# A change to a kernel

A Trainium2 kernel in Tile for eight cores. Each change is traced through the code before it is run; then its result is given, and at the end why.

## The inputs

From the reference program:

~~~python
kernel_name = 'mk_rec_standalone_d1_rec_r8_0680d7'
_drawn_inputs = setup_float32
def setup_float32(seed: int=0):
    np.random.seed(seed)
    _w = jnp.asarray
    def _rec_inputs():
        import jax
        import jax.numpy as jnp
        _rk = jax.random.key(0)
        r_x = -0.000154849 + 1.00019 * jax.random.normal(jax.random.fold_in(_rk, 1), (2048, 40, 64), jnp.float32)
        return r_x
    r_x = _rec_inputs()
    def _L0_rec_setup():
        import jax, jax.numpy as jnp
        import numpy as np
        N_FEATURE = 40
        EMBED_DIM = 64
        HIDDEN = 64
        OUT_DIM = 1
        BATCH = 256
        _ROW, _COL = np.triu_indices(N_FEATURE, k=1)
        ROW = jnp.asarray(_ROW)
        COL = jnp.asarray(_COL)
        key = jax.random.key(0)
        ks = jax.random.split(key, 7)
        s_e = 1.0 / np.sqrt(EMBED_DIM)
        s_h = 1.0 / np.sqrt(HIDDEN)
        return {'x': jax.random.normal(ks[0], (BATCH, N_FEATURE, EMBED_DIM), jnp.float32), 'W1': jax.random.uniform(ks[1], (HIDDEN, EMBED_DIM), jnp.float32, -s_e, s_e), 'b1': jax.random.uniform(ks[2], (HIDDEN,), jnp.float32, -s_e, s_e), 'W2': jax.random.uniform(ks[3], (1, HIDDEN), jnp.float32, -s_h, s_h), 'b2': jax.random.uniform(ks[4], (1,), jnp.float32, -s_h, s_h), 'Wl': jax.random.uniform(ks[5], (OUT_DIM, EMBED_DIM), jnp.float32, -s_e, s_e), 'bl': jax.random.uniform(ks[6], (OUT_DIM,), jnp.float32, -s_e, s_e)}
    _L0_rec_all = _L0_rec_setup()
    _L0_rec_in = {k: v for k, v in _L0_rec_all.items() if k in ('W1', 'b1', 'W2', 'b2', 'Wl', 'bl')}
    del _L0_rec_all
    return {'r_x': r_x, 'L0_rec_W1': _L0_rec_in['W1'], 'L0_rec_b1': _L0_rec_in['b1'], 'L0_rec_W2': _L0_rec_in['W2'], 'L0_rec_b2': _L0_rec_in['b2'], 'L0_rec_Wl': _L0_rec_in['Wl'], 'L0_rec_bl': _L0_rec_in['bl']}
def setup_float32(seed=0):
    import zlib
    import numpy as np
    out = dict(_drawn_inputs(seed))
    spreads = {}
    factors = {}
    for name, (base, spread) in spreads.items():
        noise = np.random.default_rng([zlib.crc32(name.encode()), seed]).standard_normal(out[name].shape)
        drawn = base * np.exp(spread * noise) if base else spread * noise
        out[name] = jnp.asarray(drawn.astype(out[name].dtype))
    for name, factor in factors.items():
        out[name] = (out[name] * factor).astype(out[name].dtype)
    return out
def setup_inputs():
    return {k: jnp.asarray(v).astype(jnp.bfloat16) for k, v in setup_float32(0).items()}
~~~

## The kernel

This version passes the check below.

~~~python
from concourse import mybir
from concourse.masks import make_identity
AF = mybir.ActivationFunctionType
OP = mybir.AluOpType
BF = mybir.dt.bfloat16
F32 = mybir.dt.float32
ET = mybir.EngineType
AX = mybir.AxisListType
NF, E, H, NB = 40, 64, 64, 128
BLK = 8
TILE = 24
GROUPS = (32, 32, 22)
NG = len(GROUPS)
NGB = sum(GROUPS)
PIECES = ((0, 4), (4, 8), (8, 16), (16, 24), (24, 32), (32, 40))
XI = (range(0, 4), range(28, 36), range(36, 40))
PF = range(4, 28)
NH = 14
ND, NP = 7, 5
def input_shard_spec():
    return {"r_x": (("core_a", "core_b", "hbm"), None, None)}
def _streams():
    dve, pool = [], []
    for lo, hi in ((0, 8), (8, 16), (16, 24), (24, 32), (32, 40)):
        for i in XI[0]:
            j = max(lo, i + 1)
            dve.append((i, j, hi - j))
    inner = [(i, j) for i in XI[1] for j in range(i + 1, NF)]
    first = 42
    def runs(pairs):
        out = []
        for i, j in pairs:
            if out and out[-1][0] == i and out[-1][1] + out[-1][2] == j:
                out[-1][2] += 1
            else:
                out.append([i, j, 1])
        return [tuple(r) for r in out]
    dve += runs(inner[:first])
    dve += [(i, PF.start, len(PF)) for i in XI[1]]
    dve += runs(inner[first:])
    dve += runs([(i, j) for i in XI[2] for j in range(i + 1, NF)])
    dve += [(i, PF.start, len(PF)) for i in XI[2]]
    for lo, hi in ((4, 8), (8, 16), (16, 28)):
        for i in range(PF.start, hi - 1):
            j = max(lo, i + 1)
            pool.append((i, j, hi - j))
    seen = {frozenset((i, j)) for lst in (dve, pool) for i, j0, n in lst for j in range(j0, j0 + n)}
    assert len(seen) == sum(n for lst in (dve, pool) for _, _, n in lst) == NF * (NF - 1) // 2
    return dve, pool
def _cut(pieces, most):
    out, used = [], 0
    for i, j0, n in pieces:
        while n:
            m = min(n, TILE - used % TILE)
            if m > most:
                edge = BLK - used % BLK
                m = min(m, edge if 2 * edge > BLK else edge + BLK)
            out.append((used // TILE, used % TILE, i, j0, m))
            used, j0, n = used + m, j0 + m, n - m
    return out, used
def kernel(tc, ins, outs):
    nc = tc.nc
    x, out = ins["r_x"], outs[0]
    W1, b1, W2, Wl, bl = (ins["L0_rec_" + k] for k in ("W1", "b1", "W2", "Wl", "bl"))
    with (
        tc.sbuf_pool(name="const", bufs=1) as cp,
        tc.sbuf_pool(name="pr0", bufs=ND) as prd,
        tc.sbuf_pool(name="pr1", bufs=NP) as prp,
        tc.sbuf_pool(name="hid", bufs=NH) as hp,
        tc.sbuf_pool(name="small", bufs=2) as smp,
        tc.psum_pool(name="za", bufs=2) as zap,
        tc.psum_pool(name="zd", bufs=1) as zdp,
        tc.psum_pool(name="xi", bufs=1) as xip,
        tc.psum_pool(name="lg", bufs=1) as lgp,
        tc.manual_schedule(engines={ET.PE, ET.Activation, ET.DVE, ET.Pool}),
    ):
        xs = cp.tile([128, 2, NF, E], BF, name="xs")
        xv = x[:, :, :].rearrange("(h b) i e -> b h i e", b=NB)
        w1r = cp.tile([64, 2, E], BF, name="w1r")
        wc = cp.tile([128, 3], BF, name="wc")
        def column(eng, k, v):
            for r in range(2):
                eng.dma_start(out=wc[64 * r : 64 * r + 64, k : k + 1], in_=v.rearrange("(h f) -> h f", f=1))
        blh = cp.tile([128, 1], BF, name="blh")
        nc.gpsimd.dma_start(out=w1r[:], in_=W1[:, :].rearrange("h (o e) -> h o e", o=1).to_broadcast([64, 2, E]))
        column(nc.gpsimd, 0, b1[:])
        for lo, hi in PIECES:
            nc.sync.dma_start(out=xs[:, :, lo:hi, :], in_=xv[:, :, lo:hi, :])
        column(nc.sync, 1, W2[:, :].rearrange("o h -> (o h)"))
        column(nc.sync, 2, Wl[:, :].rearrange("o h -> (o h)"))
        idn = cp.tile([128, 128], BF, name="idn")
        make_identity(nc, idn[:])
        nc.gpsimd.dma_start(out=blh[:], in_=bl[:].rearrange("(h o) -> h o", o=1).to_broadcast([128, 1]))
        idf = cp.tile([128, 128], F32, name="idf")
        warm = cp.tile([128, 128], BF, name="warm")
        nc.vector.memset(warm[:], 0.0)
        act0 = cp.tile([1, 1], F32, name="act0")
        nc.vector.memset(act0[:], 0.0)
        nc.scalar.activation(act0[:], act0[:], AF.Exp)
        w2w = cp.tile([128, 63], BF, name="w2w")
        wlw = cp.tile([128, 63], BF, name="wlw")
        w2m = cp.tile([128, 64], BF, name="w2m")
        w2b = cp.tile([128, 2], BF, name="w2b")
        wlb = cp.tile([128, 2], BF, name="wlb")
        for t in (w2w, wlw, w2m, w2b, wlb):
            nc.vector.memset(t[:], 0.0)
        wz = zap.tile([128, 2, 512], F32, name="zt", tag="zt")
        wide = warm[:, 0:1].to_broadcast([128, 512])
        def warm_up(k):
            for _ in range(k):
                nc.tensor.matmul(wz[:, 0, :], warm[:], wide, start=True, stop=True)
        warm_up(5)
        xT = cp.tile([128, NF, NB], BF, name="xT")
        w1t = cp.tile([128, H], BF, name="w1t")
        b1f = cp.tile([128, 1], F32, name="b1f")
        nb1 = cp.tile([128, 1], F32, name="nb1")
        gm = cp.tile([128, 2, NG], F32, name="gm")
        gdn = cp.tile([128, 2, 2, NG], F32, name="gdn")
        dcut, npd = _cut(_streams()[0], 11)
        pcut, npp = _cut(_streams()[1], TILE)
        assert npd % BLK == 0
        last_d = -(-npd // BLK)
        NBLK = last_d + -(-npp // BLK)
        now = [0]
        free = {"pe": 2600, "act": 1700, "dve": 800, "pool": 4100}
        LAT = 150
        INF = 10**9
        trans = [INF] * len(PIECES)
        copied = [INF] * len(PIECES)
        src = {}
        feat = [INF] * NF
        st = dict(tp=0, w=0, wdone=INF, wprep=INF, xi=0, d=0, p=0, dtime=0, z=0, zdr=None, lg=0, lgfree=INF, tail=0, zdfree=INF, lgfill=0)
        xi_ready = INF
        xi_t = [None]
        prt = {}
        pr_free = {0: [0] * ND, 1: [0] * NP}
        left = {}
        ready = []
        za = []
        za_free = [INF, INF]
        zd = None
        h = {}
        blocks = []
        lg = {}
        sm_tasks = {"pe": [], "act": [], "dve": []}
        def arrive(k):
            return 1250 + 96 * PIECES[k][1] + 1000
        def copy_piece(k, eng):
            lo, hi = PIECES[k]
            (nc.vector.tensor_copy if eng == "dve" else nc.scalar.copy)(xT[:, lo:hi, :], src[k])
            d = (67 if eng == "dve" else 107) * (hi - lo) + 60
            copied[k] = now[0] + d + LAT
            for f in range(lo, hi):
                feat[f] = copied[k]
            if k == 5:
                st["zdfree"] = copied[k]
            if k == 4:
                st["lgfree"] = copied[k]
            return d
        def transpose_piece(k):
            lo, hi = PIECES[k]
            if k == 0:
                xi_t[0] = xip.tile([128, 8, NB], BF, name="xit", tag="xi")
                v = xi_t[0][:, 0 : hi - lo, :]
            elif k % 2:
                v = zdp.tile([128, 8, NB], BF, name="zx", tag="zd")[:, 0 : hi - lo, :]
            else:
                v = lgp.tile([128, 2, 8, NB], BF, name="lgx", tag="lg")[:, 0, 0 : hi - lo, :]
            src[k] = v
            fill(v, range(lo, hi))
            d = (hi - lo) * (107 if now[0] < 4000 else 54)
            if k == 1:
                warm_up(3)
                d += 3 * 427
            trans[k] = now[0] + (hi - lo) * 107 + LAT if k < 2 else now[0] + d + LAT
            return d
        def fill(v, fs):
            for q, f in enumerate(fs):
                for r in range(2):
                    nc.tensor.transpose(v[64 * r : 64 * r + 64, q, :], xs[:, r, f, :], idn[:], tile_position=(0, 64 * r))
        def weights_pe():
            wq = zap.tile([128, 2, 512], F32, name="zt", tag="zt")
            st["wp"] = wq[:].bitcast(BF)[:, 0, 0:64]
            nc.tensor.transpose(st["wp"], w1r[:].rearrange("h k e -> h (k e)"), idn[0:64, 0:64])
            st["wdone"] = now[0] + 110 + LAT
            return 110
        def weights_act():
            nc.scalar.copy(w1t[:], st["wp"])
            st["wprep"] = now[0] + 104 + LAT
            za_free[:] = [st["wprep"], st["wprep"]]
            sm_tasks["act"].append([4700, bias_act])
            sm_tasks["dve"].append([4700, bias_dve])
            return 104
        def bias_act():
            nc.scalar.copy(b1f[:], wc[:, 0:1])
            return 53
        def bias_dve():
            nc.vector.tensor_scalar(nb1[:], wc[:, 0:1], -1.0, 0.0, OP.mult, OP.add)
            return 69
        def weights_pool():
            nc.gpsimd.tensor_copy(idf[:], idn[:])
            nc.gpsimd.tensor_copy(w2w[:, 31:32], wc[:, 1:2])
            nc.gpsimd.tensor_copy(wlw[:, 31:32], wc[:, 2:3])
            nc.gpsimd.tensor_copy(w2m[:, 32:64], wc[:, 1:2].to_broadcast([128, 32]))
            for r in range(2):
                nc.gpsimd.tensor_copy(w2b[64 * r : 64 * r + 64, r : r + 1], wc[64 * r : 64 * r + 64, 1:2])
                nc.gpsimd.tensor_copy(wlb[64 * r : 64 * r + 64, r : r + 1], wc[64 * r : 64 * r + 64, 2:3])
            return 1000
        def product(w):
            cut, key = (dcut, "d") if w == 0 else (pcut, "p")
            k, off, i, j0, m = cut[st[key]]
            if (w, k) not in prt:
                prt[w, k] = (prp if w else prd).tile([128, TILE, NB], BF, name=f"pr{w}", tag=f"pr{w}")
                pr_free[w].pop(0)
                total = npp if w else npd
                left[w, k] = min(3, -(-(total - k * TILE) // BLK))
            t = prt[w, k]
            xj = xT[:, j0 : j0 + m, :]
            if w:
                nc.gpsimd.tensor_tensor(t[:, off : off + m, :], xT[:, i : i + 1, :].to_broadcast([128, m, NB]), xj, OP.mult)
                d = 142 + 243 * m
            else:
                s = i - XI[st["xi"]].start
                nc.vector.tensor_tensor(t[:, off : off + m, :], xi_t[0][:, s : s + 1, :].to_broadcast([128, m, NB]), xj, OP.mult)
                d = 69 + 67 * m
            st[key] += 1
            total = npp if w else npd
            a, b = k * TILE + off, k * TILE + off + m
            for blk in range(a // BLK, -(-total // BLK)):
                end = min(blk * BLK + BLK, total)
                if a < end <= b:
                    ready.append((now[0] + d + LAT, w, blk, end - blk * BLK))
                elif end > b:
                    break
            return d
        def product_ready(w):
            cut, key = (dcut, "d") if w == 0 else (pcut, "p")
            if st[key] >= len(cut):
                return INF
            k, off, i, j0, m = cut[st[key]]
            t = max(feat[j0 + m - 1], feat[j0])
            if w == 0:
                if i not in XI[st["xi"]]:
                    return INF
                t = max(t, xi_ready_box[0])
            else:
                t = max(t, feat[i])
            if (w, k) not in prt:
                if not pr_free[w]:
                    return INF
                t = max(t, pr_free[w][0])
            return t
        xi_ready_box = [INF]
        def view(w, blk):
            return prt[w, blk * BLK // TILE], blk * BLK % TILE
        def z_matmuls(dst, w, blk, size, rs):
            t, b = view(w, blk)
            m = size // 2
            for c in range(2):
                for hh in range(2):
                    for r in rs:
                        p = 64 * c + 32 * hh
                        nc.tensor.matmul(
                            dst(r)[p : p + 32, : m * NB], w1t[64 * r : 64 * r + 64, 32 * hh : 32 * hh + 32],
                            t[64 * r : 64 * r + 64, b + c * m : b + c * m + m, :].rearrange("p a b -> p (a b)"),
                            start=True, stop=True, tile_position=(64 * r, p))
        def take(full):
            for q, (tt, w, blk, size) in enumerate(ready):
                if tt <= now[0] and (size == BLK or not full):
                    return ready.pop(q)
            return None
        def z_act():
            za_free.pop(0)
            _, w, blk, size = take(False)
            n = len(blocks)
            blocks.append((w, blk, size, False))
            z = zap.tile([128, 2, 512], F32, name="zt", tag="zt")
            k = 2 if st["lgfree"] > now[0] and n > BLK and n < NGB else 1
            for _ in range(k):
                z_matmuls(lambda r: z[:, r, :], w, blk, size, (0, 1))
            za.append((now[0] + 250 * k + LAT, n, z))
            return 250 * k
        def relu_act():
            TR.append(now[0])
            _, n, z = za.pop(0)
            w, blk, size, _ = blocks[n]
            m = size // 2
            ht = hp.tile([128, 2, 4, NB], BF, name="h", tag="h")
            nc.scalar.activation(ht[:, :, :m, :].rearrange("p r a b -> p r (a b)"), z[:, :, : m * NB], AF.Relu, bias=b1f[:, 0:1])
            d = 145 + 107 * size
            h[n] = [ht, now[0] + d + LAT]
            za_free.append(now[0] + d + LAT)
            return d
        def z_dve():
            if st["zdr"] is None:
                _, w, blk, size = take(True)
                st["zdr"] = [len(blocks), 0]
                blocks.append((w, blk, size, True))
            n, r = st["zdr"]
            w, blk, size, _ = blocks[n]
            z = zdp.tile([128, 512], F32, name="zd", tag="zd")
            z_matmuls(lambda r: z[:], w, blk, size, (r,))
            st["zdfree"] = INF
            st["zdz"] = (now[0] + 250 + LAT, n, r, z)
            return 250
        def relu_dve():
            _, n, r, z = st.pop("zdz")
            if r == 0:
                h[n] = [hp.tile([128, 2, 4, NB], BF, name="h", tag="h"), INF]
            hv = h[n][0][:, r].rearrange("p a b -> p (a b)")
            if n < NGB:
                nc.vector.tensor_tensor(hv, z[:], nb1[:].to_broadcast([128, 512]), OP.max)
            else:
                nc.vector.tensor_scalar(hv, z[:], b1f[:, 0:1], 0.0, OP.add, OP.max)
            d = 600
            if r == 1:
                h[n][1] = now[0] + d + LAT
                st["zdr"] = None
            else:
                st["zdr"][1] = 1
            st["zdfree"] = now[0] + d + LAT
            return d
        def relu_dve_whole():
            _, n, z = za.pop(0)
            w, blk, size, _ = blocks[n]
            blocks[n] = (w, blk, size, True)
            m = size // 2
            ht = hp.tile([128, 2, 4, NB], BF, name="h", tag="h")
            hv, zv = ht[:, :, :m, :].rearrange("p r a b -> p r (a b)"), z[:, :, : m * NB]
            if n < NGB:
                nc.vector.tensor_tensor(hv, zv, nb1[:].rearrange("p (o f) -> p o f", o=1).to_broadcast([128, 2, m * NB]), OP.max)
            else:
                nc.vector.tensor_scalar(hv, zv, b1f[:, 0:1], 0.0, OP.add, OP.max)
            d = 130 + 133 * size
            h[n] = [ht, now[0] + d + LAT]
            za_free.append(now[0] + d + LAT)
            return d
        def hid_count():
            return len(h) + len(za)
        def lg_ready():
            n = st["lg"]
            if n >= len(blocks) or n not in h:
                return INF
            if n < NGB:
                return max(h[n][1], st["lgfree"])
            return max(h[n][1], st.get("lgrfree", INF))
        def used(n):
            w, blk, size, _ = blocks[n]
            k = blk * BLK // TILE
            left[w, k] -= 1
            if left[w, k] == 0:
                pr_free[w].append(now[0] + 250 + LAT)
        def lg_block():
            n = st["lg"]
            st["lg"] += 1
            w, blk, size, dv = blocks[n]
            t, b = view(w, blk)
            ht = h.pop(n)[0]
            m = size // 2
            if n >= NGB:
                a = lgr()
                for q in range(m):
                    for r in range(2):
                        s0 = (n - NGB) * BLK + 2 * q
                        nc.tensor.matmul(a[:, r, s0 : s0 + 2], ht[:, r, q, :], w2b[:], start=True, stop=True)
                return 27 * size
            g = 0
            while n >= sum(GROUPS[: g + 1]):
                g += 1
            size_g, first = GROUPS[g], sum(GROUPS[:g])
            if n == first:
                lg[g] = lgp.tile([128, 2, 512], F32, name="lgt", tag="lg")
                lg[g, 0] = lg[g, 1] = 0
            row = size_g - 1 - lg[g, 1] if dv else lg[g, 0]
            lg[g, int(dv)] += 1
            last = n == first + size_g - 1
            nd = lg[g, 1]
            a = lg[g]
            for u in range(2):
                for v in range(2):
                    nc.tensor.matmul(
                        a[32 * v : 32 * v + 32, u, :], w2w[64 * u : 64 * u + 64, 31 - row : 63 - row],
                        ht[64 * u : 64 * u + 64, v, :, :].rearrange("p a b -> p (a b)"),
                        start=n == first, stop=last and nd == 0, tile_position=(64 * u, 32 * v))
                    nc.tensor.matmul(
                        a[64 + 32 * v : 96 + 32 * v, u, :], wlw[64 * u : 64 * u + 64, 31 - row : 63 - row],
                        t[64 * u : 64 * u + 64, b + 4 * v : b + 4 * v + 4, :].rearrange("p a b -> p (a b)"),
                        start=n == first, stop=last, tile_position=(64 * u, 64 + 32 * v))
            used(n)
            d = 250
            if last:
                if nd:
                    c0 = 32 - (size_g - nd)
                    for u in range(2):
                        for v in range(2):
                            nc.tensor.matmul(
                                a[32 * v : 32 * v + 32, u, :], w2m[64 * u : 64 * u + 64, c0 : c0 + 32],
                                wc[64 * u : 64 * u + 64, 0:1].to_broadcast([64, 512]),
                                start=False, stop=True, tile_position=(64 * u, 32 * v))
                    d += 250
                st["lgfree"] = INF
                softmax(g, now[0] + d + LAT)
            return d
        def lgr():
            if "lgr" not in lg:
                lg["lgr"] = xip.tile([128, 4, 128], F32, name="lgr", tag="xi")
            return lg["lgr"]
        def s_ready():
            n = max(st["tail"], NGB)
            st["tail"] = n
            return st.get("lgrfree", INF) if n < len(blocks) else INF
        def s_block():
            n = st["tail"]
            st["tail"] += 1
            w, blk, size, _ = blocks[n]
            t, b = view(w, blk)
            m, a = size // 2, lgr()
            for q in range(m):
                for u in range(2):
                    s0 = (n - NGB) * BLK + 2 * q + u
                    nc.tensor.matmul(a[:, 2:4, s0], t[:, b + u * m + q, :], wlb[:], start=True, stop=True)
            used(n)
            return 27 * size
        def softmax(g, t0):
            a, K = lg[g], GROUPS[g]
            ev = smp.tile([128, 2, 512], F32, name="ev", tag="ev")
            e = smp.tile([128, 2, 4, 2, 32], F32, name="e", tag="e")
            ess = [smp.tile([128, 256], F32, name=f"es{q}", tag=f"es{q}") for q in range(4)]
            s = {"n": 0}
            def evac():
                nc.scalar.copy(ev[:], a[:])
                s["tt"] = lgp.tile([128, 2, 4, 128], F32, name="tt", tag="lg")
                for uu in range(2):
                    for q in (0, 2):
                        sm_tasks["pe"].append([now[0] + 905 + LAT, transposes(uu, q)])
                return 905
            def transposes(u, q0):
                def go():
                    for q in (q0, q0 + 1):
                        nc.tensor.transpose(s["tt"][:, u, q, :], ev[:, u, 128 * q : 128 * q + 128], idf[:])
                    s["n"] += 1
                    if s["n"] == 4:
                        sm_tasks["dve"].append([now[0] + 430 + LAT, biggest])
                    return 430
                return go
            def biggest():
                lv = s["tt"][:].rearrange("p c q (w r k) -> p w r (c q) k", w=2, r=2)[:, 0, :, :, :K]
                nc.vector.tensor_reduce(gm[:, :, g : g + 1], lv, axis=AX.XY, op=OP.max, negate=True)
                d = 60 + 16 * K
                for r in range(2):
                    sm_tasks["act"].append([now[0] + d + LAT, exps(r)])
                return d
            def exps(r):
                def go():
                    lv = s["tt"][:].rearrange("p c q (w r k) -> p w r q c k", w=2, r=2)[:, 0, r, :, :, :K]
                    nc.scalar.activation(e[:, r, :, :, :K], lv, AF.Exp, bias=gm[:, r, g : g + 1], accum_out=gdn[:, 0, r, g : g + 1])
                    d = 240 + 7 * K
                    sm_tasks["dve"].append([now[0] + d + LAT, sums(r)])
                    return d
                return go
            def sums(r):
                def go():
                    sv = s["tt"][:, r].rearrange("p q (w k) -> p w q k", w=2)[:, 1]
                    if K == 32:
                        nc.vector.scalar_tensor_tensor(
                            ess[r][:].rearrange("p (q k) -> p q k", q=4), sv, blh[:, 0:1], e[:, r].rearrange("p q c k -> p q (c k)"),
                            OP.add, OP.mult, accum_out=gdn[:, 1, r, g : g + 1])
                    else:
                        ec = gn2
                        for c in range(2):
                            nc.vector.scalar_tensor_tensor(
                                ess[2 * r + c][:, 0 : 4 * K].rearrange("p (q k) -> p q k", q=4), sv[:, :, 32 * c : 32 * c + K], blh[:, 0:1],
                                e[:, r, :, c, :K], OP.add, OP.mult, accum_out=ec[:, r, c : c + 1])
                        nc.vector.tensor_tensor(gdn[:, 1, r, g : g + 1], ec[:, r, 0:1], ec[:, r, 1:2], OP.add)
                    d = 130 + 8 * K + (200 if K < 32 else 0)
                    if r == 1:
                        st["lgfree"] = now[0] + d + LAT + 400
                        if g == NG - 1:
                            sm_tasks["dve"].append([now[0] + d + 60, combine1])
                    return d
                return go
            sm_tasks["act"].append([t0, evac])
        gn2 = cp.tile([128, 2, 2], F32, name="gn2")
        mx = cp.tile([128, 2, 1], F32, name="mx")
        df = cp.tile([128, 2, NG], F32, name="df")
        wt = cp.tile([128, 2, NG], F32, name="wt")
        dn = cp.tile([128, 2, 2, NG], F32, name="dn")
        sm = cp.tile([128, 2, 2], F32, name="sm")
        def combine1():
            nc.vector.tensor_reduce(mx[:], gm[:], axis=AX.X, op=OP.min)
            nc.vector.tensor_tensor(df[:], mx[:].to_broadcast([128, 2, NG]), gm[:], OP.subtract)
            sm_tasks["act"].append([now[0] + 300 + LAT, combine2])
            return 300
        def combine2():
            nc.scalar.activation(wt[:], df[:], AF.Exp)
            sm_tasks["dve"].append([now[0] + 200 + LAT, combine3])
            return 100
        def combine3():
            for q in range(2):
                nc.vector.tensor_tensor(dn[:, q], wt[:], gdn[:, q], OP.mult)
            nc.vector.tensor_reduce(sm[:].rearrange("p a (b o) -> p a b o", o=1), dn[:], axis=AX.X, op=OP.add)
            return 400
        def due(lst):
            return next((q for q, s in enumerate(lst) if s[0] <= now[0]), None)
        def soon(lst, d):
            return any(now[0] < s[0] <= now[0] + d for s in lst)
        def new_zd(nready):
            if st["zdfree"] <= now[0] and st["zdr"] is None and hid_count() < NH - 1 and nready >= 2 and len(blocks) < NBLK - 2:
                if any(q[0] <= now[0] and q[3] == BLK for q in ready):
                    return z_dve()
            return None
        def pick_pe():
            t = now[0]
            if not st["w"] and st["tp"] >= 1 and t >= 3150 and (st["tp"] >= 2 or t > 3400):
                st["w"] = 1
                return weights_pe()
            if st["tp"] < 1 and arrive(0) > t:
                return None
            nready = sum(1 for q in ready if q[0] <= t)
            urgent = len(za) == 0
            if urgent and za_free and za_free[0] <= t and nready and hid_count() < NH - 1:
                return z_act()
            if st["zdr"] is not None and st["zdr"][1] == 1 and st["zdfree"] <= t:
                return z_dve()
            q = due(sm_tasks["pe"])
            if q is not None and not urgent:
                return sm_tasks["pe"].pop(q)[1]()
            if not urgent:
                d = new_zd(nready)
                if d:
                    return d
            if za_free and za_free[0] <= t and nready and hid_count() < NH - 1:
                return z_act()
            k = st["tp"]
            if k < len(PIECES) and arrive(k) <= t:
                ok = copied[k - 2] if k >= 3 else 0
                if ok <= t:
                    st["tp"] += 1
                    d = transpose_piece(k)
                    if k == 0:
                        xi_ready_box[0] = t + d + LAT
                    return d
            d = new_zd(nready)
            if d:
                return d
            q = due(sm_tasks["pe"])
            if q is not None:
                return sm_tasks["pe"].pop(q)[1]()
            if lg_ready() <= t:
                return lg_block()
            if s_ready() <= t:
                return s_block()
            if st["xi"] < len(XI) - 1 and st["d"] < len(dcut) and dcut[st["d"]][2] not in XI[st["xi"]]:
                if st["dtime"] <= t:
                    st["xi"] += 1
                    xi_t[0] = xip.tile([128, 8, NB], BF, name="xit", tag="xi")
                    fs = XI[st["xi"]]
                    fill(xi_t[0][:, 0 : len(fs), :], fs)
                    xi_ready_box[0] = t + 54 * len(fs) + LAT
                    return 54 * len(fs)
            return None
        def pick_copy(eng):
            for k in range(len(PIECES)):
                if copied[k] == INF and trans[k] <= now[0]:
                    return copy_piece(k, eng)
            return None
        def pick_act():
            if st["w"] == 1 and st["wdone"] <= now[0]:
                st["w"] = 2
                return weights_act()
            q = due(sm_tasks["act"])
            if q is not None:
                return sm_tasks["act"].pop(q)[1]()
            if soon(sm_tasks["act"], 200):
                return None
            if za and za[0][0] <= now[0]:
                return relu_act()
            return pick_copy("act")
        def pick_dve():
            t = now[0]
            can_p = product_ready(0) <= t
            if not (can_p and len(ready) < 2):
                d = pick_copy("dve")
                if d:
                    return d
            q = due(sm_tasks["dve"])
            if q is not None:
                return sm_tasks["dve"].pop(q)[1]()
            can_r = "zdz" in st and st["zdz"][0] <= t
            if can_r and not (can_p and len(ready) < 3):
                return relu_dve()
            if st["d"] == len(dcut) and za and za[0][0] <= t and free["act"] > t + 250:
                return relu_dve_whole()
            if soon(sm_tasks["dve"], 300) and len(ready) > 4:
                return None
            if can_p and not ("zdz" in st and st["zdz"][0] <= t + (400 if len(ready) > 8 else 150) and len(ready) > 4):
                d = product(0)
                st["dtime"] = t + d + LAT
                if st["d"] == len(dcut):
                    st["lgrfree"] = t + d + LAT
                return d
            return None
        def pick_pool():
            if st["p"] == 3 and "idf" not in st:
                if now[0] < 6400:
                    return None
                st["idf"] = 1
                return weights_pool()
            return product(1) if product_ready(1) <= now[0] else None
        TR = []
        picks = (("pe", pick_pe), ("act", pick_act), ("dve", pick_dve), ("pool", pick_pool))
        while st["lg"] < NBLK or st["tail"] < NBLK or any(sm_tasks.values()):
            for eng, pick in picks:
                if free[eng] <= now[0]:
                    d = pick()
                    if d:
                        free[eng] = now[0] + d
            now[0] += 10
            assert now[0] < 200000, (st, za_free, len(blocks), hid_count(), sm_tasks)
        print("MODEL", now[0], len(TR), st["dtime"], [q[4] for q in dcut])
        a, n = lg["lgr"], NF * (NF - 1) // 2 - NGB * BLK
        tm = smp.tile([128, 2, 1], F32, name="tm")
        nc.vector.tensor_reduce(tm[:], a[:, 0:2, :n], axis=AX.X, op=OP.max, negate=True)
        nm = smp.tile([128, 2, 1], F32, name="nm")
        nc.vector.tensor_tensor(nm[:], tm[:], mx[:], OP.min)
        dm = smp.tile([128, 2, 1], F32, name="dm")
        nc.vector.tensor_tensor(dm[:], nm[:], mx[:], OP.subtract)
        e = smp.tile([128, 2, 128], F32, name="e2", tag="e2")
        es = smp.tile([128, 2, 128], F32, name="es2", tag="es2")
        td = smp.tile([128, 2, 2], F32, name="td")
        wl = smp.tile([128, 2], F32, name="wl")
        td2 = smp.tile([128, 2, 2], F32, name="td2")
        for r in range(2):
            nc.scalar.activation(e[:, r, :n], a[:, r, :n], AF.Exp, bias=nm[:, r, :], accum_out=td[:, 0, r : r + 1])
            if r == 0:
                nc.scalar.activation(wl[:], dm[:].rearrange("p r o -> p (r o)"), AF.Exp)
        nc.vector.scalar_tensor_tensor(es[:, 0, :n], a[:, 2, :n], blh[:, 0:1], e[:, 0, :n], OP.add, OP.mult, accum_out=td[:, 1, 0:1])
        nc.vector.tensor_tensor(td2[:], sm[:], wl[:].rearrange("p (o r) -> p o r", o=1).to_broadcast([128, 2, 2]), OP.mult)
        nc.vector.scalar_tensor_tensor(es[:, 1, :n], a[:, 3, :n], blh[:, 0:1], e[:, 1, :n], OP.add, OP.mult, accum_out=td[:, 1, 1:2])
        ts = smp.tile([128, 2, 2], F32, name="ts")
        nc.vector.tensor_tensor(ts[:], td[:], td2[:], OP.add)
        yb = smp.tile([128, 2], BF, name="yb")
        rc = smp.tile([128, 2], F32, name="rc")
        nc.vector.reciprocal(rc[:], ts[:, 0])
        nc.vector.tensor_tensor(yb[:], ts[:, 1], rc[:], OP.mult)
        yp = lgp.tile([2, 128], BF, name="yp", tag="lg")
        nc.tensor.transpose(yp[:], yb[:], idn[:])
        mine = smp.tile([2, 128], BF, name="mine")
        nc.vector.tensor_copy(mine[:], yp[:])
        every = smp.tile([2, 8, 128], BF, name="every")
        with tc.collective(replica_groups=[list(range(8))], shared_outs=[every[:]], sems=1) as cc:
            (recv,) = cc.sems
            inc = cc.remote_dma_broadcast_einops(every[:], mine[:], remote_sem=recv, repeat="R p f -> S p R f")
            cc.wait_inc(recv, inc, acquire=[every[:]])
        nc.sync.dma_start(out=out[:, :].rearrange("(r p f) o -> p r (f o)", r=8, p=2), in_=every[:])
~~~

## The check

Each version is built for the chip and then run in the instruction-level simulator with its race detector on. The run must end, and the outputs must be finite and agree with the reference within bounds. A version can fail by a data race, a semaphore race, a deadlock, NaN or inf, wrong values, a read of memory that it has not written, or a refusal by the build. The simulator fills memory that was never written with NaN and refuses most reads of bytes that still belong to an earlier tile. Tile gives a tile its slot at its first write; tiles of one tag take their slots in the order in which the code first writes them, while other ready work may be reordered; a deadlock over slots is found when the kernel is built. The race detector takes semaphore waits and drains, with what follows from them, as order. Queue order serves between TensorE's matmuls and transposes, except in the row-tile case below; on another engine it does not order a compute instruction's write after an earlier compute instruction's read, whatever the distance. It also counts as data races, when nothing orders them, two engines on one PSUM bank and 32-partition quadrant, reads included; two matmuls from different row tiles of one tiling mode into one bank and quadrant; and two Pool instructions in which different Q7 cores both read or both write the same 16 partitions, the cores being counted from each operand's start partition. A wait on an engine's compute instruction covers its earlier compute instructions. Most reads of SBUF or PSUM bytes last written under another tensor's name are refused, padding included.

## Change 1, to the kernel above

~~~diff
--- before.py
+++ after.py
@@ -168,12 +168,11 @@
                 v = lgp.tile([128, 2, 8, NB], BF, name="lgx", tag="lg")[:, 0, 0 : hi - lo, :]
             src[k] = v
             fill(v, range(lo, hi))
-            d = (hi - lo) * (107 if now[0] < 4000 else 54)
+            trans[k] = whole((hi - lo) * (107 if now[0] < 4000 else 54), 64) + LAT
             if k == 1:
                 warm_up(3)
-                d += 3 * 427
-            trans[k] = now[0] + (hi - lo) * 107 + LAT if k < 2 else now[0] + d + LAT
-            return d
+                whole(3 * 427, 64)
+            return 10
         def fill(v, fs):
             for q, f in enumerate(fs):
                 for r in range(2):
@@ -182,8 +181,8 @@
             wq = zap.tile([128, 2, 512], F32, name="zt", tag="zt")
             st["wp"] = wq[:].bitcast(BF)[:, 0, 0:64]
             nc.tensor.transpose(st["wp"], w1r[:].rearrange("h k e -> h (k e)"), idn[0:64, 0:64])
-            st["wdone"] = now[0] + 110 + LAT
-            return 110
+            st["wdone"] = whole(110, 64) + LAT
+            return 10
         def weights_act():
             nc.scalar.copy(w1t[:], st["wp"])
             st["wprep"] = now[0] + 104 + LAT
@@ -253,12 +252,31 @@
         xi_ready_box = [INF]
         def view(w, blk):
             return prt[w, blk * BLK // TILE], blk * BLK % TILE
+        rt = [0, 0]
+        ZT = 240
+        def whole(d, k):
+            t = max(now[0], *rt) + (0 if st.get("mode", k) == k else 108)
+            st["mode"] = k
+            rt[:] = [t + d, t + d]
+            return t + d
+        def halves(k=1):
+            t = now[0] + (0 if st.get("mode", 32) == 32 else 108)
+            st["mode"] = 32
+            order = (0, 1) if rt[0] <= rt[1] else (1, 0)
+            for r in order:
+                rt[r] = max(t, rt[r]) + k * ZT
+            return order, max(rt)
+        def half(r):
+            t = now[0] + (0 if st.get("mode", 32) == 32 else 108)
+            st["mode"] = 32
+            rt[r] = max(t, rt[r]) + ZT
+            return rt[r]
         def z_matmuls(dst, w, blk, size, rs):
             t, b = view(w, blk)
             m = size // 2
-            for c in range(2):
-                for hh in range(2):
-                    for r in rs:
+            for r in rs:
+                for c in range(2):
+                    for hh in range(2):
                         p = 64 * c + 32 * hh
                         nc.tensor.matmul(
                             dst(r)[p : p + 32, : m * NB], w1t[64 * r : 64 * r + 64, 32 * hh : 32 * hh + 32],
@@ -276,10 +294,11 @@
             blocks.append((w, blk, size, False))
             z = zap.tile([128, 2, 512], F32, name="zt", tag="zt")
             k = 2 if st["lgfree"] > now[0] and n > BLK and n < NGB else 1
+            order, end = halves(k)
             for _ in range(k):
-                z_matmuls(lambda r: z[:, r, :], w, blk, size, (0, 1))
-            za.append((now[0] + 250 * k + LAT, n, z))
-            return 250 * k
+                z_matmuls(lambda r: z[:, r, :], w, blk, size, order)
+            za.append((end + LAT, n, z))
+            return 10
         def relu_act():
             TR.append(now[0])
             _, n, z = za.pop(0)
@@ -301,8 +320,8 @@
             z = zdp.tile([128, 512], F32, name="zd", tag="zd")
             z_matmuls(lambda r: z[:], w, blk, size, (r,))
             st["zdfree"] = INF
-            st["zdz"] = (now[0] + 250 + LAT, n, r, z)
-            return 250
+            st["zdz"] = (half(r) + LAT, n, r, z)
+            return 10
         def relu_dve():
             _, n, r, z = st.pop("zdz")
             if r == 0:
@@ -344,12 +363,13 @@
             if n < NGB:
                 return max(h[n][1], st["lgfree"])
             return max(h[n][1], st.get("lgrfree", INF))
-        def used(n):
+        h_end = [0]
+        def used(n, end):
             w, blk, size, _ = blocks[n]
             k = blk * BLK // TILE
             left[w, k] -= 1
             if left[w, k] == 0:
-                pr_free[w].append(now[0] + 250 + LAT)
+                pr_free[w].append(end + LAT)
         def lg_block():
             n = st["lg"]
             st["lg"] += 1
@@ -361,9 +381,10 @@
                 a = lgr()
                 for q in range(m):
                     for r in range(2):
-                        s0 = (n - NGB) * BLK + 2 * q
+                        s0 = column_of(n) + 2 * q
                         nc.tensor.matmul(a[:, r, s0 : s0 + 2], ht[:, r, q, :], w2b[:], start=True, stop=True)
-                return 27 * size
+                h_end[0] = whole(27 * size, 128)
+                return 10
             g = 0
             while n >= sum(GROUPS[: g + 1]):
                 g += 1
@@ -376,7 +397,8 @@
             last = n == first + size_g - 1
             nd = lg[g, 1]
             a = lg[g]
-            for u in range(2):
+            order, end = halves()
+            for u in order:
                 for v in range(2):
                     nc.tensor.matmul(
                         a[32 * v : 32 * v + 32, u, :], w2w[64 * u : 64 * u + 64, 31 - row : 63 - row],
@@ -386,21 +408,22 @@
                         a[64 + 32 * v : 96 + 32 * v, u, :], wlw[64 * u : 64 * u + 64, 31 - row : 63 - row],
                         t[64 * u : 64 * u + 64, b + 4 * v : b + 4 * v + 4, :].rearrange("p a b -> p (a b)"),
                         start=n == first, stop=last, tile_position=(64 * u, 64 + 32 * v))
-            used(n)
-            d = 250
+            used(n, end)
             if last:
                 if nd:
                     c0 = 32 - (size_g - nd)
-                    for u in range(2):
+                    order, end = halves()
+                    for u in order:
                         for v in range(2):
                             nc.tensor.matmul(
                                 a[32 * v : 32 * v + 32, u, :], w2m[64 * u : 64 * u + 64, c0 : c0 + 32],
                                 wc[64 * u : 64 * u + 64, 0:1].to_broadcast([64, 512]),
                                 start=False, stop=True, tile_position=(64 * u, 32 * v))
-                    d += 250
                 st["lgfree"] = INF
-                softmax(g, now[0] + d + LAT)
-            return d
+                softmax(g, end + LAT)
+            return 10
+        def column_of(n):
+            return sum(blk[2] for blk in blocks[NGB:n])
         def lgr():
             if "lgr" not in lg:
                 lg["lgr"] = xip.tile([128, 4, 128], F32, name="lgr", tag="xi")
@@ -417,10 +440,11 @@
             m, a = size // 2, lgr()
             for q in range(m):
                 for u in range(2):
-                    s0 = (n - NGB) * BLK + 2 * q + u
+                    s0 = column_of(n) + 2 * q + u
                     nc.tensor.matmul(a[:, 2:4, s0], t[:, b + u * m + q, :], wlb[:], start=True, stop=True)
-            used(n)
-            return 27 * size
+            end = whole(27 * size, 128)
+            used(n, end)
+            return 10
         def softmax(g, t0):
             a, K = lg[g], GROUPS[g]
             ev = smp.tile([128, 2, 512], F32, name="ev", tag="ev")
@@ -439,9 +463,10 @@
                     for q in (q0, q0 + 1):
                         nc.tensor.transpose(s["tt"][:, u, q, :], ev[:, u, 128 * q : 128 * q + 128], idf[:])
                     s["n"] += 1
+                    end = whole(430, 128)
                     if s["n"] == 4:
-                        sm_tasks["dve"].append([now[0] + 430 + LAT, biggest])
-                    return 430
+                        sm_tasks["dve"].append([end + LAT, biggest])
+                    return 10
                 return go
             def biggest():
                 lv = s["tt"][:].rearrange("p c q (w r k) -> p w r (c q) k", w=2, r=2)[:, 0, :, :, :K]
@@ -514,7 +539,7 @@
             if not st["w"] and st["tp"] >= 1 and t >= 3150 and (st["tp"] >= 2 or t > 3400):
                 st["w"] = 1
                 return weights_pe()
-            if st["tp"] < 1 and arrive(0) > t:
+            if st["tp"] < 1 and arrive(0) > t or min(rt) > t:
                 return None
             nready = sum(1 for q in ready if q[0] <= t)
             urgent = len(za) == 0
@@ -538,7 +563,7 @@
                     st["tp"] += 1
                     d = transpose_piece(k)
                     if k == 0:
-                        xi_ready_box[0] = t + d + LAT
+                        xi_ready_box[0] = trans[0]
                     return d
             d = new_zd(nready)
             if d:
@@ -556,8 +581,8 @@
                     xi_t[0] = xip.tile([128, 8, NB], BF, name="xit", tag="xi")
                     fs = XI[st["xi"]]
                     fill(xi_t[0][:, 0 : len(fs), :], fs)
-                    xi_ready_box[0] = t + 54 * len(fs) + LAT
-                    return 54 * len(fs)
+                    xi_ready_box[0] = whole(54 * len(fs), 64) + LAT
+                    return 10
             return None
         def pick_copy(eng):
             for k in range(len(PIECES)):
@@ -618,6 +643,7 @@
             now[0] += 10
             assert now[0] < 200000, (st, za_free, len(blocks), hid_count(), sm_tasks)
         print("MODEL", now[0], len(TR), st["dtime"], [q[4] for q in dcut])
+        assert all(blk[2] == BLK for blk in blocks[:NGB])
         a, n = lg["lgr"], NF * (NF - 1) // 2 - NGB * BLK
         tm = smp.tile([128, 2, 1], F32, name="tm")
         nc.vector.tensor_reduce(tm[:], a[:, 0:2, :n], axis=AX.X, op=OP.max, negate=True)
~~~

### Trace

1. The diff, in its order.
   - `transpose_piece`: `trans[k]` comes from `whole(...)`, and the return value is 10. The matmuls and `warm_up(3)` stay.
   - `weights_pe`: model time only.
   - New `rt`, `whole`, `halves`, `half`: Python numbers only.
   - `z_matmuls`: loop order becomes `r`, `c`, `hh`. It touches zt (two banks) and zd (one bank).
   - `z_act` passes `order`. `z_dve` changes time only.
   - `used(n, end)`: the time pushed into `pr_free`.
   - `lg_block`: `for u in order`, and `column_of(n)` replaces `(n - NGB) * BLK`. It touches lg and lgr.
   - `s_block`: `column_of`. Softmax transposes: time only.
   - `pick_pe`: gate `min(rt) > t`. The xi fill: time only.
   - An assert on the sizes of `blocks[:NGB]`.

2. Names. `whole`, `halves` and `half` are defined below `transpose_piece` and `weights_pe`, but those run only inside the `while` loop, after every `def`. `st["mode"]` is a fresh key, read through `st.get`. `h_end` is a list that is written and never read. `column_of` is called only after `blocks` exists. No name is unbound.

3. Row tiles in the z matmuls. With r=0 the stationary rows are 0..63 and the output is `z[:, 0, :]`; with r=1 they are rows 64..127 and `z[:, 1, :]`. `zt` is [128, 2, 512] fp32, so each r has its own 2 KiB bank. Does the new order let row tiles 0 and 64 meet in one bank? For `order=(1,0)` and k=2 the sequence is four into bank 1, four into bank 0, then the same again: each bank sees one row tile only. The Trainium skill's PSUM page says different row tiles must not access one bank together; here they never share one. In `zd` both r use one bank, but `st["zdfree"] = INF` holds until `relu_dve` is emitted, and the second half takes a new tile in that single slot, which waits for the DVE read. Closed.

4. Accumulation in `lg_block`. For each u, v: w2w goes to partitions 32v..32v+31 of bank u, and wlw to 64+32v of bank u. `start=n == first` clears one bank and quadrant, and each such pair receives exactly one matmul per block. Swapping u only swaps the banks. First trip n=0: four w2w and four wlw starts, eight distinct bank-quadrants. Middle n=40: all accumulate. Last n=31, 63 or 85: w2m adds with `start=False` after the w2w matmuls, on row tile u again. No start falls between the adds of another group. Sums and row tiles are intact.

5. The lgr columns. Pairs: 780 in all; Pool has 24·23/2 = 276, DVE 504. Blocks: 63 + 35 = 98, the last Pool block having size 4. Grouped: 86·8 = 688; the tail has 92 pairs. Could the partial block land before n=97 and leave a gap? `column_of(n)` sums the sizes of `blocks[86:n]`: n=86 gives 0, n=87 gives 8; if the partial one is n=95, then n=95 starts at 72, n=96 at 76, n=97 at 84, ending at 92. `lg_block` writes s0, s0+1 for q<m, where column c carries pair `b + c*m + q`; `s_block` writes `s0 + u` from `b + u*m + q`. The same pair meets the same column. `relu_dve_whole` rewrites the tuple with the same size. All 92 columns are written before the tail reads `:n`.

6. The new assert needs the size-4 block at n >= 86. Pool's products alone cost 276·243 = 67 us plus 142 ns a piece, starting near 4.1 us, so the last block is ready after about 71 us. Roughly 98 blocks pass ACT at about 1 us each, with DVE sharing. A partial block enters `ready` only after Pool's very last product. Having 12 or more blocks unconsumed then would likely need a large backlog. The exact trip is not computable by hand; a refusal here stays a small possibility.

7. Slots, since emission order changes. Is any new tile first written before the older tile's last access is emitted? zt: `za_free` grows only in the relu functions. zd: shown in step 3; pieces 3 and 5 need `copied[k - 2]`, which is INF until the copy is emitted. lg: piece 4 needs `copied[2]`, then `lgfree` is `copied[4]`, INF after a group, set again in `sums(1)`. xi: refilled after `dtime`; lgr waits for `lgrfree`, set after the last DVE product. hid: at most 13 counted plus one uncounted zd block makes 14, equal to `NH`. The new early returns of 10 do not bypass these lists.

8. Product tiles. `used(n, end)` is still called after the wlw reads or the `s_block` reads are emitted. One odd place: `z_dve` appends a tail block at r=0, so `s_block` may count it as used before r=1 is emitted. DVE products are then finished, since `lgrfree` is set; for Pool the r=1 matmul waits on DVE only, and `new_zd` stops at `NBLK - 2`. PE does not wait on Pool there, so no cycle is visible.

9. Constants before use. Piece 0 at 2640 ends at 3068; piece 1 ends at 3498, plus 1281 of warm-up gives 4779; `weights_pe` ends near 4890; `weights_act` is near 5040, the same as before. z cannot be emitted before about 5300, its relu ends after 6.8 us. Pool finishes three products (871 + 628 + 385) from about 4130, near 6020, and emits `weights_pool` at 6400. So w2w, wlw and w2b are written before the first `lg_block`. `bias_act` is due at 4700 and popped ahead of `relu_act`; `bias_dve` likewise ahead of `relu_dve`. Closed by a margin of some 400 ns.

10. Progress of the model. `min(rt) > t` blocks PE only while both halves are busy, and every rt is finite, so the loop continues. The oldest block is always in za, zd or h, so `lg` advances; 200000 is far off.

11. Weighing. The loop reorder keeps each row tile in its own bank, the column change is consistent on both sides, and slots are still gated on emitted readers. The riskiest new access is the column-packed write into lgr, closed by `sum(blk[2] for blk in blocks[NGB:n])` in both writers. What remains is the schedule-dependent assert. A pass is forecast.

Verdict before the run: it passes the check (chance of passing: 88 in 100).

### Result

The version passed the check.

## Why change 1 passed

A near version read memory that it had not written, or went out of bounds:

~~~text
concourse.bass_interp.WorkerFailure: Worker process crashed during simulation: 1 (exit code 1), 2 (exit code 1), 3 (exit code 1), 4 (exit code 1), 5 (exit code 1), 6 (exit code 1), 7 (exit code 1), 8 (exit code 1)
Worker 1 raised RuntimeError: Attempt to read data for psum tensor lgr_2404 (id: 136) accessed memory that's potentially conflicting with
- xit_1900 (line 579, id: 105)
(The other workers' errors are in this exception's `raised`, and on stderr.)
~~~

From that version to this one:

~~~diff
--- before.py
+++ after.py
@@ -382,5 +382,5 @@
                 for q in range(m):
                     for r in range(2):
-                        s0 = (n - NGB) * BLK + 2 * q
+                        s0 = column_of(n) + 2 * q
                         nc.tensor.matmul(a[:, r, s0 : s0 + 2], ht[:, r, q, :], w2b[:], start=True, stop=True)
                 h_end[0] = whole(27 * size, 128)
@@ -423,4 +423,6 @@
                 softmax(g, end + LAT)
             return 10
+        def column_of(n):
+            return sum(blk[2] for blk in blocks[NGB:n])
         def lgr():
             if "lgr" not in lg:
@@ -439,5 +441,5 @@
             for q in range(m):
                 for u in range(2):
-                    s0 = (n - NGB) * BLK + 2 * q + u
+                    s0 = column_of(n) + 2 * q + u
                     nc.tensor.matmul(a[:, 2:4, s0], t[:, b + u * m + q, :], wlb[:], start=True, stop=True)
             end = whole(27 * size, 128)
@@ -642,4 +644,5 @@
             assert now[0] < 200000, (st, za_free, len(blocks), hid_count(), sm_tasks)
         print("MODEL", now[0], len(TR), st["dtime"], [q[4] for q in dcut])
+        assert all(blk[2] == BLK for blk in blocks[:NGB])
         a, n = lg["lgr"], NF * (NF - 1) // 2 - NGB * BLK
         tm = smp.tile([128, 2, 1], F32, name="tm")
~~~

The easiest break is the tail's column packing in `lgr`. The 98 blocks hold 780 pairs: 97 have size 8 and Pool's last has size 4. After 86 grouped blocks, 92 pairs remain, and the tail reads `a[:, 0:2, :n]`, `a[:, r, :n]`, `a[:, 2, :n]` and `a[:, 3, :n]` with n = 92.

The near version used `(n - NGB) * BLK + 2 * q`, which fills columns 0 to 91 only if the size-4 block is number 97. Taken as number 95, for example, it writes 72 to 75, the next block starts at 80, and 76 to 79 are never written. `lgr` shares tag "xi" with `xit`, so those bytes last belonged to `xit`; the message names exactly these two tensors. The reader is likely the first reduction over `lgr`; the message names no instruction, and the block's real position is not printed.

`sum(blk[2] for blk in blocks[NGB:n])`, used by both writers, packs the blocks without a gap in any order inside the tail. The assert demands that the grouped blocks be full.

The old formula also stood in the kernel before the change. Its pass implies that the short block came last there. `blocks` is filled in the order of the modelled times, which the change alters. The deciding rule, that most reads of bytes last written under another tensor's name are refused, is the check's, and such a refusal is shown by the message.

On a chip. No chip run of this version is shown, and a pass in the simulator leaves that open.

The trace in hindsight. The forecast was right, and by the real cause: step 5 decided it. It asked whether the size-4 block could land before number 97 and leave a gap, and its figures recount: 276 + 504 = 780 pairs, 63 + 35 = 98 blocks, 92 in the tail, and starts 72, 76, 84 ending at 92. 

Step 6 rested on an estimate of the modelled times rather than a count: its 71 us is 4.1 + 67 and leaves out the 142 ns a piece that it names, so it is a lower bound. The pass settles its doubt: the assert on `blocks[:NGB]` held, so the short block came at number 86 or later. The odd place in step 8, an early `used` while half a block is still to be emitted, did no harm in this run if it arose at all.

To carry over. When a change alters the modelled times that decide the order of blocks, check every index computed from a block's number for the assumption that the short block comes last. Count the written columns against the range read, above all in a slot that held another tile.
